# Layer-0 first pass: squaring of centred rows moved from GpSimd to Vector, row-scale stages spread over two trips, and centring re-placed on the GpSimd queue

A Trainium2 kernel in raw Bass, reviewed for correctness before it was run.

## The reference

~~~python
import numpy as np
import jax
import jax.numpy as jnp
def _softmax(x, axis=-1):
    return jax.nn.softmax(x, axis=axis)
def _gelu(x):
    return jax.nn.gelu(x, approximate=True)
def _silu(x):
    return jax.nn.silu(x)
def _sigmoid(x):
    return jax.nn.sigmoid(x)
def _layernorm(x, axis=-1, eps=1e-05):
    m = jnp.mean(x, axis=axis, keepdims=True)
    v = jnp.var(x, axis=axis, keepdims=True)
    return (x - m) / jnp.sqrt(v + eps)
def _scatter_add(tgt, idx, src, axis=0):
    return tgt.at[idx].add(src)
def _segment_sum(src, seg, n):
    return jax.ops.segment_sum(src, seg, n)
kernel_name = 'mk_adj_preln_d2_adj_r2_9d2d4d'
def setup_inputs(seed: int=0):
    np.random.seed(seed)
    _w = jnp.asarray
    def _rec_inputs():
        import jax
        import jax.numpy as jnp
        _gk = jax.random.key(seed)
        x = -0.000929 + 1 * jax.random.normal(jax.random.fold_in(_gk, 1), (8192, 128), jnp.float32)
        _w = (1.0 + jnp.arange(8192, dtype=jnp.float32)) ** (-0.5)
        _w = _w / _w.mean()
        _pij = jnp.clip(0.00195312 * _w[:, None] * _w[None, :], 0.0, 1.0)
        _a = jax.random.uniform(jax.random.fold_in(_gk, 2), (8192, 8192)) < _pij
        _a = jnp.logical_or(_a, jnp.eye(8192, dtype=bool))
        _af = _a.astype(jnp.float32)
        _af = _af * jax.random.uniform(jax.random.fold_in(_gk, 3), (8192, 8192), jnp.float32, 0.05, 1)
        adj = _af
        return (x, adj)
    x, adj = _rec_inputs()
    def _L0_gnn_setup():
        import jax, jax.numpy as jnp
        import numpy as np
        N = 4096
        D_IN = 128
        D_OUT = 128
        key = jax.random.key(seed)
        k1, k2, k3, k4 = jax.random.split(key, 4)
        x = jax.random.normal(k1, (N, D_IN), dtype=jnp.float32)
        adj = jax.random.uniform(k2, (N, N), dtype=jnp.float32)
        bound = 1.0 / np.sqrt(D_IN)
        W = jax.random.uniform(k3, (D_OUT, D_IN), minval=-bound, maxval=bound, dtype=jnp.float32)
        b = jax.random.uniform(k4, (D_OUT,), minval=-bound, maxval=bound, dtype=jnp.float32)
        return {'x': x, 'adj': adj, 'W': W, 'b': b}
    _L0_gnn_all = _L0_gnn_setup()
    _L0_gnn_in = {k: v for k, v in _L0_gnn_all.items() if k in ('W', 'b')}
    del _L0_gnn_all
    def _L1_gnn_setup():
        import jax, jax.numpy as jnp
        import numpy as np
        MIN_NORM = 1e-15
        PROJ_EPS = 1e-05
        C = 1.0
        def artanh(x):
            x = jnp.clip(x, -1.0 + 1e-07, 1.0 - 1e-07)
            return 0.5 * (jnp.log1p(x) - jnp.log1p(-x))
        def logmap0(p, c):
            sqrt_c = c ** 0.5
            norm = jnp.maximum(jnp.linalg.norm(p, axis=-1, keepdims=True), MIN_NORM)
            return p * (artanh(sqrt_c * norm) / (sqrt_c * norm))
        def expmap0(u, c):
            sqrt_c = c ** 0.5
            norm = jnp.maximum(jnp.linalg.norm(u, axis=-1, keepdims=True), MIN_NORM)
            return jnp.tanh(sqrt_c * norm) * u / (sqrt_c * norm)
        def proj(x, c):
            norm = jnp.maximum(jnp.linalg.norm(x, axis=-1, keepdims=True), MIN_NORM)
            maxnorm = (1.0 - PROJ_EPS) / c ** 0.5
            return jnp.where(norm > maxnorm, x / norm * maxnorm, x)
        def dense_att(x, adj, w, b):
            d = x.shape[-1]
            s_left = x @ w[:d]
            s_right = x @ w[d:]
            score = jax.nn.sigmoid(s_left[:, None] + s_right[None, :] + b[0])
            return adj * score
        key = jax.random.key(seed)
        k1, k2, k3, k4 = jax.random.split(key, 4)
        n, d = (4096, 128)
        x = jax.random.normal(k1, (n, d), jnp.float32) * 0.01
        adj = (jax.random.uniform(k2, (n, n), jnp.float32) < 0.005).astype(jnp.float32)
        std = 1.0 / np.sqrt(2 * d)
        w_par = jax.random.normal(k3, (2 * d,), jnp.float32) * std
        w_chi = jax.random.normal(k4, (2 * d,), jnp.float32) * std
        b_par = jnp.zeros((1,), jnp.float32)
        b_chi = jnp.zeros((1,), jnp.float32)
        return {'x': x, 'adj': adj, 'w_par': w_par, 'b_par': b_par, 'w_chi': w_chi, 'b_chi': b_chi}
    _L1_gnn_all = _L1_gnn_setup()
    _L1_gnn_in = {k: v for k, v in _L1_gnn_all.items() if k in ('w_par', 'b_par', 'w_chi', 'b_chi')}
    del _L1_gnn_all
    return {'x': x, 'adj': adj, 'L0_gnn_W': _L0_gnn_in['W'], 'L0_gnn_b': _L0_gnn_in['b'], 'L1_gnn_w_par': _L1_gnn_in['w_par'], 'L1_gnn_b_par': _L1_gnn_in['b_par'], 'L1_gnn_w_chi': _L1_gnn_in['w_chi'], 'L1_gnn_b_chi': _L1_gnn_in['b_chi']}
def reference(x, adj, L0_gnn_W, L0_gnn_b, L1_gnn_w_par, L1_gnn_b_par, L1_gnn_w_chi, L1_gnn_b_chi):
    import jax
    import jax.numpy as jnp
    def _L0_gnn_ref(x, adj, W, b):
        import jax, jax.numpy as jnp
        import numpy as np
        N = 4096
        D_IN = 128
        D_OUT = 128
        rowsum = adj.sum(axis=1)
        d_inv_sqrt = jnp.power(rowsum, -0.5)
        d_inv_sqrt = jnp.where(jnp.isinf(d_inv_sqrt), 0.0, d_inv_sqrt)
        adj_norm = d_inv_sqrt[:, None] * adj * d_inv_sqrt[None, :]
        h = adj_norm @ x
        return h @ W.T + b
    def _L1_gnn_ref(x, adj, w_par, b_par, w_chi, b_chi):
        import jax, jax.numpy as jnp
        import numpy as np
        MIN_NORM = 1e-15
        PROJ_EPS = 1e-05
        C = 1.0
        def artanh(x):
            x = jnp.clip(x, -1.0 + 1e-07, 1.0 - 1e-07)
            return 0.5 * (jnp.log1p(x) - jnp.log1p(-x))
        def logmap0(p, c):
            sqrt_c = c ** 0.5
            norm = jnp.maximum(jnp.linalg.norm(p, axis=-1, keepdims=True), MIN_NORM)
            return p * (artanh(sqrt_c * norm) / (sqrt_c * norm))
        def expmap0(u, c):
            sqrt_c = c ** 0.5
            norm = jnp.maximum(jnp.linalg.norm(u, axis=-1, keepdims=True), MIN_NORM)
            return jnp.tanh(sqrt_c * norm) * u / (sqrt_c * norm)
        def proj(x, c):
            norm = jnp.maximum(jnp.linalg.norm(x, axis=-1, keepdims=True), MIN_NORM)
            maxnorm = (1.0 - PROJ_EPS) / c ** 0.5
            return jnp.where(norm > maxnorm, x / norm * maxnorm, x)
        def dense_att(x, adj, w, b):
            d = x.shape[-1]
            s_left = x @ w[:d]
            s_right = x @ w[d:]
            score = jax.nn.sigmoid(s_left[:, None] + s_right[None, :] + b[0])
            return adj * score
        x_tangent = logmap0(x, C)
        adj_att_par = dense_att(x_tangent, adj, w_par, b_par)
        adj_att_chi = dense_att(x_tangent, adj.T, w_chi, b_chi)
        support_t = adj_att_chi @ x_tangent + adj_att_par @ x_tangent
        return proj(expmap0(support_t, C), C)
    h = jnp.maximum(_layernorm(x, axis=-1), 0.0)
    x = x + _L0_gnn_ref(h, adj, L0_gnn_W, L0_gnn_b)
    h = jnp.maximum(_layernorm(x, axis=-1), 0.0)
    x = x + _L1_gnn_ref(h, adj, L1_gnn_w_par, L1_gnn_b_par, L1_gnn_w_chi, L1_gnn_b_chi)
    return x
_drawn_inputs = setup_inputs
def setup_inputs(seed=0):
    import zlib
    import numpy as np
    out = dict(_drawn_inputs(seed))
    spreads = {}
    factors = {'L1_gnn_w_par': 24.931, 'L1_gnn_w_chi': 28.932}
    for name, (base, spread) in spreads.items():
        noise = np.random.default_rng([zlib.crc32(name.encode()), seed]).standard_normal(out[name].shape)
        drawn = base * np.exp(spread * noise) if base else spread * noise
        out[name] = jnp.asarray(drawn.astype(out[name].dtype))
    for name, factor in factors.items():
        out[name] = (out[name] * factor).astype(out[name].dtype)
    return out
~~~

## The kernel before

This version passed the check below.

Parts that the change does not touch are left out, as marked.

~~~python
import concourse.bass as bass
from concourse import mybir
from contextlib import ExitStack
F32 = mybir.dt.float32
F32R = mybir.dt.float32r
U32 = mybir.dt.uint32
ALU = mybir.AluOpType
ACT = mybir.ActivationFunctionType
AX = mybir.AxisListType.X
P = 128
KT = 4
B = P * KT
LN_EPS = 1e-5
ARTANH_MAX = 1.0 - 1e-7
MIN_NORM_SQ = 1e-30
MAX_NORM = 1.0 - 1e-5
SERIES_SQ = 0.0625
RSQRT_SEED = 0x5F3759DF
class Segment:
    def __init__(self, G, n, items, blocks, a_use, turned):
        self.G, self.n, self.items, self.blocks = G, n, items, blocks
        self.prods = [i for i in items if i[3]]
        self.nprod = len(self.prods)
        self.a_use, self.turned = dict(a_use), dict(turned)
def t_after(n):
# ... lines 26 to 28 left out
class Panel:
    def __init__(self, phase, G, index):
        self.phase, self.G, self.index = phase, G, index
        self.segments = []
def plan_panels(NB):
    PASS_ORDER = {1: list(range(NB)), 2: [14, 15, 0, 1, 12, 13, 10, 11, 8, 9, 6, 7, 4, 5, 2, 3]}
# ... lines 35 to 38 left out
    for phase in (1, 2):
        for G in PASS_ORDER[phase]:
# ... lines 41 to 57 left out
            for n, what in todo:
# ... lines 59 to 61 left out
                seg = Segment(G, n, items, blocks, a_use, turned)
                pan.segments.append(seg)
                slot += len(items)
                blocks += n * seg.nprod
                for b, _, _, multiplied in items:
                    a_use[b] += n
                    turned[b] += n * multiplied
            pan.multiplies = any(g.nprod for g in pan.segments)
            pan.blocks_end = blocks
            index += pan.multiplies
            panels.append(pan)
    return panels, turned
def gnn_kernel(nc, x, adj, W0, b0, w_par, b_par, w_chi, b_chi, out, x1_dram, t_dram):
    N, D = x.shape
    NB = N // B
    NT = N // P
# ... lines 78 to 88 left out
    with ctx:
        def sb(name, shape, dt=F32):
            return ctx.enter_context(nc.sbuf_tensor(name, shape, dt))
        def sem(name):
            return ctx.enter_context(nc.semaphore(name))
# ... lines 94 to 108 left out
        WT = sb("WT", [P, P])
# ... lines 110 to 117 left out
        x_buf = temps[:, 0:2 * B].rearrange("p (r c) -> p r c", r=2)
        cen_buf = temps[:, 2 * B:4 * B].rearrange("p (r c) -> p r c", r=2)
        sq_buf = temps[:, 4 * B:6 * B].rearrange("p (r c) -> p r c", r=2)
        t_buf = temps[:, 6 * B:8 * B].rearrange("p (r c) -> p r c", r=2)
        h_buf = cen_buf
        hsq_buf = sq_buf
        sig_par = shared[:, 0:6 * B].rearrange("p (r k c) -> p r k c", r=3, k=2)
        chi = shared[:, 6 * B:16 * B].rearrange("p (r k c) -> p r k c", r=5, k=2)
# ... lines 126 to 129 left out
        T = ctx.enter_context(nc.psum_tensor("T", [P, 3, 2, B], F32))
        acc = [ctx.enter_context(nc.psum_tensor(f"acc{i}", [P, B], F32)) for i in range(2)]
        TQ = [T[:, k // 2, k % 2, :] for k in range(KT)]
        U = T[:, 2, 0, :]
        V = T[:, 2, 1, :]
# ... lines 135 to 142 left out
        at_used = sem("at_used")
        y_hi_done = sem("y_hi_done")
        y_split = sem("y_split")
        sv_ready = sem("sv_ready")
        sv_read = sem("sv_read")
        x_loaded = [sem(f"x_loaded{s}") for s in range(2)]
        mean_ready = sem("mean_ready")
        centred = sem("centred")
        y_done = sem("y_done")
        acc_stored = sem("acc_stored")
        const_loaded = sem("const_loaded")
        const_ready = sem("const_ready")
        wt_psum = sem("wt_psum")
        wt_ready = sem("wt_ready")
        zero_ready = sem("zero_ready")
        reps_ready = sem("reps_ready")
        z_done = sem("z_done")
        u_done = sem("u_done")
        u_read = sem("u_read")
        xb_ready = sem("xb_ready")
        x1_ready = sem("x1_ready")
        norm_start = sem("norm_start")
        ln_in = sem("ln_in")
        ln_out = sem("ln_out")
        t_ready = sem("t_ready")
        outT_zeroed = sem("outT_zeroed")
        x1_stored = sem("x1_stored")
        t_stored = sem("t_stored")
        layer0_over = sem("layer0_over")
        dve_step = sem("dve_step")
        act_turns = sem("act_turns")
        sp_turns = sem("sp_turns")
        pool_turns = sem("pool_turns")
        pool_step = sem("pool_step")
        pool_steps = [0]
        pair_loaded = [sem(f"pair_loaded{s}") for s in range(2)]
        pair_t_loaded = [sem(f"pair_t_loaded{s}") for s in range(2)]
        turned = sem("turned")
        par_sig = sem("par_sig")
        chi_sig = sem("chi_sig")
        chi_done = sem("chi_done")
        par_done = sem("par_done")
        mixed = sem("mixed")
        unit_used = sem("unit_used")
        outh_added = sem("outh_added")
        outg_added = sem("outg_added")
        x1_back = sem("x1_back")
        s_turned = sem("s_turned")
        s_copied = sem("s_copied")
        s_squared = sem("s_squared")
        norm_in = sem("norm_in")
        tanh_out = sem("tanh_out")
        scale_ready = sem("scale_ready")
        s_scaled = sem("s_scaled")
        fin_ready_dve = sem("fin_ready_dve")
        fin_ready_pool = sem("fin_ready_pool")
        out_stored = sem("out_stored")
        block = ctx.enter_context(nc.Block())
        PAIRS = NB // 2
        def each_run(eng, seg, body):
            if seg.n > 1:
                with eng.Fori(0, seg.n) as j:
                    body(j)
            else:
                body(0)
        def positions(G):
            for i in range(NB // 2):
                yield i, (i + 1) % (NB // 2), i % 2, G * (NB // 4) + i // 2, G * 30 + 4 * i
        UNITS_G = 30
        TAIL_UNIT = UNITS_G * NB
        TAIL_USE = NB * (NB // 4)
        @block.sync
        def _(sp):
# ... lines 216 to 218 left out
            for pan in pass1:
                G = pan.G
                for seg in pan.segments:
                    def run(j):
                        for b, H0, step, multiplied in seg.items:
                            sp.wait_ge(rowsummed_dve[b], seg.a_use[b] + 1 + j)
# ... lines 225 to 228 left out
                            sp.dma_start(ablk[:, b, :, :], adj_v[G, H0 + step * j]).then_inc(a_loaded[b], 16)
                    each_run(sp, seg, run)
                    if seg is pan.segments[0] and G + 1 < NB:
                        if G >= 1:
                            sp.wait_ge(centred, G)
                        load_x(G + 1)
            first_use = set(range(4))
            for q, pan in enumerate(pass2):
                G = pan.G
                for seg in pan.segments:
                    def run(j):
                        for b, H0, step, _ in seg.items:
                            if b in first_use:
# ... lines 242 to 245 left out
                            sp.dma_start(ablk[:, b, :, :], adj_v[G, H0 + step * j]).then_inc(a_loaded[b], 16)
                    each_run(sp, seg, run)
                if q % 2:
                    p = q // 2
# ... lines 250 to 252 left out
                    else:
                        sp.wait_ge(centred, NB)
                    load_x(pairs[p])
                    load_x(pairs[p] + 1)
# ... lines 257 to 260 left out
            def load_pair(G, H, slot, last_unit):
                sp.wait_ge(turned, last_unit + 6)
                sp.wait_ge(chi_done, last_unit + 6)
                if H is None:
                    sp.dma_start(ablk[:, 2 * slot + 1, :, :], adj_v[G, G]).then_inc(pair_loaded[slot], 32)
                    sp.wait_ge(unit_used, last_unit + 6)
                    sp.dma_start(tile_of(tg[slot][:, 0, :]), t_v[G]).then_inc(pair_t_loaded[slot], 32)
                else:
# ... lines 269 to 272 left out
                    sp.dma_start(tile_of(tg[slot][:, 1, :]), t_v[H]).then_inc(pair_t_loaded[slot], 16)
            with sp.Fori(0, NB) as G:
                for i, r, slot, _, unit in positions(G):
                    load_pair(G, (G + r) % NB if r else None, slot, unit - (5 if i else 3))
# ... lines 277 to 289 left out
        def _(pe):
# ... lines 291 to 414 left out
            outg, outh = acc[0], acc[1]
            def turn(d, slot, blk, half, unit, first_of_use=None):
                if first_of_use is not None:
                    pe.wait_ge(pair_loaded[slot], 32 * first_of_use + 32)
# ... lines 419 to 424 left out
                mm.then_inc(turned, 1)
            def multiply(d, slot, which, half, unit, bank, start, stop, first_of_use=None):
                if first_of_use is not None:
                    pe.wait_ge(pair_t_loaded[slot], 32 * first_of_use + 32)
# ... lines 429 to 484 left out
        def _(act):
# ... lines 486 to 519 left out
            for number, pan in enumerate(panels):
# ... lines 521 to 526 left out
                for seg in pan.segments:
                    def run(j):
                        prod = 0
                        for n, (b, H0, step, multiplied) in enumerate(seg.items):
# ... lines 531 to 535 left out
                            def row_sum(m):
                                H = H0 + step * j
# ... lines 538 to 546 left out
                            if multiplied:
                                nth = seg.blocks + prod + seg.nprod * j
                                H = H0 + step * j
# ... lines 550 to 554 left out
                                nc.scalar.copy(y_hi[:, (seg.blocks + prod) % 2, :], y_sb[:, H, :]).then_inc(y_hi_done, 1)
                            for half in range(2):
                                if multiplied:
                                    high_part(2 * half)
                                if pan.phase == 1:
                                    row_sum(half)
                                if multiplied:
                                    high_part(2 * half + 1)
                                if half == 0 and pan.phase == 2 and seg.n == 1:
                                    after_half_block(before + n)
                            prod += multiplied
                            if tangent_panel and seg.n == 1 and before + n == size - 1 == t_after(size):
                                tT_copies((q - 3) // 2)
                    def after_half_block(b):
# ... lines 569 to 573 left out
                        if tangent_panel and b == t_after(size) + 1:
                            tT_copies((q - 3) // 2)
                    each_run(act, seg, run)
                    before += seg.n * len(seg.items)
                    if seg is pan.segments[0] and number and panels[number - 1].phase == 1 and panels[number - 1].multiplies:
                        acc_copy(panels[number - 1])
            score_copies(PAIRS - 2, acc[(i + 1) % 2])
# ... lines 581 to 585 left out
            act.preload_act_table_set("sigmoid_and_others")
            def sigmoids(d, O, C, half, unit):
                act.wait_ge(par_done, unit + 1)
                act.sem_inc(act_turns, 1)
                for k in range(2):
                    c = C * KT + 2 * half + k
                    a = nc.scalar.activation(sig_par[:, d % 3, k, :], left_par_bc[:, bass.ts(O, B)], ACT.Sigmoid,
                                             bias=right[:, c, 0:1])
# ... lines 594 to 596 left out
                for k in range(2):
                    c = C * KT + 2 * half + k
                    a = nc.scalar.activation(chi[:, d % 5, k, :], left_chi_bc[:, bass.ts(O, B)], ACT.Sigmoid,
                                             bias=right[:, c, 1:2])
                a.then_inc(chi_sig, 1)
            with act.Fori(0, NB) as G:
                for i, r, slot, use, unit in positions(G):
                    H = (G + r) % NB if r else G
# ... lines 605 to 607 left out
                            sigmoids(d + v, H, G, v, unit + v)
                        for v in range(2):
                            sigmoids(d + 2 + v, G, H, v, unit + 2 + v)
                    else:
                        for v in range(2):
                            sigmoids(d + v, G, G, v, unit + v)
            for g in range(NB // 2):
                H, d = g + NB // 2, 4 * g
                for v in range(2):
                    sigmoids(d + v, H, g, v, TAIL_UNIT + d + v)
                for v in range(2):
                    sigmoids(d + 2 + v, g, H, v, TAIL_UNIT + d + 2 + v)
            for g in range(NB):
                act.wait_ge(s_turned, g + 1)
                nc.scalar.copy(s_all[:, g, :], T[:, g % 4 // 2, g % 2, :]).then_inc(s_copied, 1)
            act.wait_ge(norm_in, 1)
            nc.scalar.activation(fin[:, 5, :], fin[:, 4, :], ACT.Tanh).then_inc(tanh_out, 1)
        @block.gpsimd
        def _(pool):
            pool.sem_inc(chi_done, 5)
            nc.gpsimd.memset(ident[:, :], 0.0).then_inc(zero_ready, 1)
            pool.wait_ge(zero_ready, 1)
            nc.gpsimd.affine_select(out=ident[:, :], in_=ident[:, :], compare_op=ALU.not_equal, fill=1.0, base=0,
                                    pattern=[[-1, P]], channel_multiplier=1).then_inc(const_ready, 1)
            nc.gpsimd.memset(outT[:, 0:B], 0.0).then_inc(outT_zeroed, 1)
            def centre(g):
                s = g % 2
                pool.wait_ge(mean_ready, g + 1)
                if g >= 2:
                    pool.wait_ge(y_done, g - 1)
                x3 = x_buf[:, s, :].rearrange("p (m d) -> p m d", m=KT)
                c3 = cen_buf[:, s, :].rearrange("p (m d) -> p m d", m=KT)
                nc.gpsimd.tensor_tensor(c3, x3, small[:, s, 0:KT].unsqueeze(2).to_broadcast([P, KT, P]), ALU.subtract)\
                    .then_inc(pool_step, 1)
                pool_steps[0] += 1
                pool.wait_ge(pool_step, pool_steps[0])
                nc.gpsimd.tensor_tensor(sq_buf[:, s, :], cen_buf[:, s, :], cen_buf[:, s, :], ALU.mult).then_inc(centred, 1)
            def y_parts(pan, seg, after_block=None):
                def run(j):
                    for n, (_, H0, step, _) in enumerate(seg.prods):
                        ys = (seg.blocks + n) % 2
                        H = H0 + step * j
                        nth = seg.blocks + n + seg.nprod * j
                        pool.wait_ge(y_hi_done, nth + 1)
                        pool.sem_inc(pool_turns, 1)
                        nc.gpsimd.tensor_tensor(y_lo[:, ys, :], y_sb[:, H, :], y_hi[:, ys, :].bitcast(F32), ALU.subtract)\
                            .then_inc(y_split, 1)
                        if after_block:
                            after_block(n)
                if seg.nprod:
                    each_run(pool, seg, run)
            centre(0)
            for pan in pass1:
                G = pan.G
                for seg in pan.segments:
                    if seg is pan.segments[-1] and G and G + 1 < NB and len(pan.segments) > 1:
                        centre(G + 1)
                    y_parts(pan, seg)
                if G + 1 < NB and (not G or len(pan.segments) == 1):
                    centre(G + 1)
            def pair_rows(v, p):
                return v[pairs[p]:pairs[p] + 2].rearrange("g p m d -> p g m d")
            def buf_rows(buf):
                return buf[:, :, :].rearrange("p g (m d) -> p g m d", m=KT)
            def store_x1(p):
                pool.wait_ge(x1_ready, p + 1)
                pool.dma_start(pair_rows(x1_v, p), buf_rows(x_buf)).then_inc(x1_stored, 16)
            def store_t(p):
                pool.wait_ge(t_ready, p + 1)
                pool.dma_start(pair_rows(t_v, p), buf_rows(t_buf)).then_inc(t_stored, 16)
            def clear(p):
                pool.wait_ge(sv_ready, 7 * p + 7)
                nc.gpsimd.memset(outT[:, pairs[p] * B:(pairs[p] + 2) * B], 0.0).then_inc(outT_zeroed, 1)
            def add_bias(p):
                for s in range(2):
                    pool.wait_ge(x_loaded[s], 16 * (NB // 2 + p + 1))
                    x3 = x_buf[:, s, :].rearrange("p (m d) -> p m d", m=KT)
                    nc.gpsimd.tensor_tensor(x3, x3, b_bc[:, :].unsqueeze(1).to_broadcast([P, KT, P]), ALU.add)\
                        .then_inc(xb_ready, 1)
            for q, pan in enumerate(pass2):
                def after_block(b):
                    if b == 0:
                        add_bias(q // 2 - 1)
                    if b == 1 and q >= 4:
                        clear(q // 2 - 2)
                for n, seg in enumerate(pan.segments):
                    y_parts(pan, seg, after_block if n == 0 and q >= 2 and q % 2 == 0 else None)
                if q >= 2:
                    if q % 2:
                        store_t((q - 3) // 2)
                    else:
# ... lines 699 to 703 left out
            clear(PAIRS - 1)
            pool.wait_ge(x1_stored, 16 * PAIRS)
            pool.wait_ge(t_stored, 16 * PAIRS)
            pool.drain().then_inc(layer0_over, 1)
            pool.wait_ge(layer0_over, 4)
            def times_adj(d, slot, blk, half, unit, use=None):
                if use is not None:
                    pool.wait_ge(pair_loaded[slot], 32 * use + 32)
                pool.wait_ge(chi_sig, unit + 1)
                i = nc.gpsimd.tensor_tensor(chi[:, d % 5, :, :], chi[:, d % 5, :, :],
                                            ablk[:, 2 * slot + blk, 2 * half:2 * half + 2, :], ALU.mult)
                i.then_inc(chi_done, 1)
            with pool.Fori(0, NB) as G:
                for i, r, slot, use, unit in positions(G):
                    if r:
# ... lines 719 to 727 left out
            sq4 = shared[:, 0:N].rearrange("p (g c) -> p g c", c=B)
            pool.wait_ge(outg_added, NB + NB // 2 + 1)
            for g in range(NB):
                if g % 3 != 1:
                    pool.wait_ge(s_copied, g + 1)
                    nc.gpsimd.tensor_tensor(sq4[:, g, :], s_all[:, g, :], s_all[:, g, :], ALU.mult).then_inc(s_squared, 1)
            pool.wait_ge(scale_ready, 1)
            pool.wait_ge(x1_back, 16 * NB)
            for g in range(2, NB, 3):
                s3 = s_all[:, g, :].rearrange("p (m d) -> p m d", m=KT)
                scale = fin[:, 6, g * KT:(g + 1) * KT].unsqueeze(2).to_broadcast([P, KT, P])
                nc.gpsimd.tensor_tensor(s3, s3, scale, ALU.mult).then_inc(s_scaled, 1)
                pool.wait_ge(s_scaled, g // 3 + 1)
                nc.gpsimd.tensor_tensor(s_all[:, g, :], s_all[:, g, :], x1_all[:, g, :], ALU.add).then_inc(fin_ready_pool, 1)
        @block.vector
        def _(dve):
# ... lines 744 to 748 left out
            def rsqrt_seed(r, w, a, sh):
                step(nc.vector.tensor_scalar(a[sh].bitcast(U32), w[sh].bitcast(U32), 1, None, ALU.logical_shift_right))
                step(nc.vector.tensor_scalar(r[sh].bitcast(U32), a[sh].bitcast(U32), -1.0, float(RSQRT_SEED), ALU.mult, ALU.add))
            def newton(r, w, a, sh):
                step(nc.vector.tensor_tensor(a[sh], r[sh], r[sh], ALU.mult))
                step(nc.vector.scalar_tensor_tensor(out=a[sh], in0=a[sh], scalar=-0.5, in1=w[sh], op0=ALU.mult, op1=ALU.mult))
                step(nc.vector.scalar_tensor_tensor(out=r[sh], in0=a[sh], scalar=1.5, in1=r[sh], op0=ALU.add, op1=ALU.mult))
            def rows(a):
                return a.rearrange("p (m d) -> p m d", m=KT)
# ... lines 758 to 761 left out
            dve.sem_inc(lo_done, 4)
            dve.sem_inc(par_done, 3)
            dve.sem_inc(mixed, 5)
            dve.sem_inc(outh_added, 1)
            dve.sem_inc(outg_added, 1)
            dve.wait_ge(const_loaded, 16 * 8)
            for c in range(2):
                nc.vector.tensor_copy(w_left_rep[:, c, :], w_left[:, c:c + 1].to_broadcast([P, P])).then_inc(reps_ready, 1)
            def mean_of(g):
                s = g % 2
                dve.wait_ge(x_loaded[s], 16 * (g // 2 + 1))
                if g >= 2:
                    dve.wait_ge(centred, g - 1)
                if g:
                    dve.wait_ge(mean_ready, g)
                step(nc.vector.reduce_sum(small[:, 2, 0:KT], rows(x_buf[:, s, :]), AX))
                nc.vector.tensor_scalar(small[:, s, 0:KT], small[:, 2, 0:KT], 1.0 / D, None, ALU.mult).then_inc(mean_ready, 1)
            def low_parts(seg, n, j, half):
                for k in (2 * half, 2 * half + 1):
                    h = KT * (seg.blocks + n) + k + KT * seg.nprod * j
                    dve.wait_ge(hi_done, h + 1)
                    nc.vector.tensor_tensor(at_lo[:, k, :], TQ[k], at_hi[:, k, :].bitcast(F32), ALU.subtract)\
                        .then_inc(lo_done, 1)
            lo, hi = slice(0, KT), slice(KT, 2 * KT)
            both = (slice(None), slice(0, 2 * KT))
            low = (slice(None), lo)
            w1, r1, a1, filled = small[:, 3, :], small[:, 4, :], small[:, 5, :], small[:, 6, :]
            def y_sums(g):
                for s in range(4):
                    dve.wait_ge(rowsummed_dve[s], 4 * (g + 1) + 1)
                    dve.wait_ge(rowsummed_act[s], 8 * (g + 1) + 1)
                step(nc.vector.reduce_sum(w1[:, hi], rowparts[:, g % 2, :, :], AX))
                dve.wait_ge(centred, g + 1)
                step(nc.vector.reduce_sum(w1[:, lo], rows(sq_buf[:, g % 2, :]), AX))
            def y_variance(g):
                step(nc.vector.tensor_scalar(filled[:, hi], w1[:, hi], 0.0, None, ALU.is_gt))
                step(nc.vector.tensor_scalar(w1[:, lo], w1[:, lo], 1.0 / D, LN_EPS, ALU.mult, ALU.add))
                step(nc.vector.tensor_scalar(w1[:, hi], w1[:, hi], MIN_NORM_SQ, None, ALU.max))
            def y_seed(g):
                rsqrt_seed(r1, w1, a1, both)
            def y_newton(g):
                newton(r1, w1, a1, both)
            def y_scale(g):
                step(nc.vector.tensor_tensor(dinv[:, g * KT:(g + 1) * KT], r1[:, hi], filled[:, hi], ALU.mult))
                step(nc.vector.tensor_tensor(a1[:, lo], r1[:, lo], dinv[:, g * KT:(g + 1) * KT], ALU.mult))
            def y_rows(g):
                nc.vector.scalar_tensor_tensor(out=rows(y_sb[:, g, :]), in0=rows(cen_buf[:, g % 2, :]), scalar=0.0,
                                               in1=wide(a1[:, lo]), op0=ALU.max, op1=ALU.mult).then_inc(y_done, 1)
            Y_STAGES = (y_sums, y_variance, y_seed, y_newton, y_newton, y_newton, y_scale, y_rows)
            mean_of(0)
            for pan in pass1:
                G = pan.G
                for seg in pan.segments:
                    def run(j, stages=()):
                        prod = 0
                        for n, (b, H0, step_H, multiplied) in enumerate(seg.items):
                            def row_sum(m):
                                H = H0 + step_H * j
                                if m == 2:
                                    dve.wait_ge(a_loaded[b], 16 * (seg.a_use[b] + 1) + 16 * j)
                                i = nc.vector.reduce_sum(rowparts[:, pan.G % 2, m, bass.ds(H, 1)], ablk[:, b, m, :], AX)
                                if m == 3:
                                    i.then_inc(rowsummed_dve[b], 1)
                            for half in range(2):
                                if multiplied:
                                    low_parts(seg, prod, j, half)
                                row_sum(2 + half)
                                if stages:
                                    stages[2 * n + half](G - 1)
                            prod += multiplied
                    if seg is pan.segments[-1] and G and G + 1 < NB and len(pan.segments) > 1:
                        mean_of(G + 1)
                    if seg is pan.segments[0] and G:
                        run(0, Y_STAGES)
                        if seg.n > 1:
                            with dve.Fori(1, seg.n) as j:
                                run(j)
                    else:
                        each_run(dve, seg, run)
                if G + 1 < NB and (not G or len(pan.segments) == 1):
                    mean_of(G + 1)
            def pair(a):
                return a[:, :, :].rearrange("p s (m d) -> p (s m) d", m=KT)
            def pair_wide(a):
                return a.unsqueeze(2).to_broadcast([P, 2 * KT, P])
            sm, mean, var, w, r, a = (small[:, n, :] for n in (7, 8, 9, 10, 11, 12))
            n2, rn, norm = (small[:, n, :] for n in (13, 14, 15))
            f, x2, poly, near0 = (small[:, n, :] for n in (16, 17, 18, 19))
            al = (slice(None), slice(None))
            def add_passes(q):
                g, i = pass2[q].G, pass2[q].index
                dve.wait_ge(at_used, KT * pass2[q].blocks_end + 5)
                if g:
                    dve.wait_ge(acc_stored, g)
                else:
                    dve.wait_ge(outT_zeroed, 1)
                o = outT[:, g * B:(g + 1) * B]
                nc.vector.tensor_tensor(o, acc[i % 2][:, :], o, ALU.add).then_inc(z_done, 1)
            def scale_rows(p):
                for s, bank in ((0, U), (1, V)):
                    g = pairs[p] + s
                    dve.wait_ge(u_done, 2 * p + s + 1)
                    nc.vector.tensor_tensor(rows(hsq_buf[:, s, :]), rows(bank), wide(dinv[:, g * KT:(g + 1) * KT]), ALU.mult)\
                        .then_inc(u_read, 1)
            def add_x(p):
                dve.wait_ge(u_read, 2 * p + 2)
                dve.wait_ge(xb_ready, 2 * p + 2)
                nc.vector.tensor_tensor(x_buf[:, :, :], hsq_buf[:, :, :], x_buf[:, :, :], ALU.add).then_inc(x1_ready, 1)
            def mean_rows(p):
                dve.wait_ge(x1_ready, p + 1)
                step(nc.vector.reduce_sum(sm, pair(x_buf), AX))
                step(nc.vector.tensor_scalar(mean, sm, 1.0 / D, None, ALU.mult))
            def centre_rows(p):
                nc.vector.tensor_tensor(pair(h_buf), pair(x_buf), pair_wide(mean), ALU.subtract).then_inc(norm_start, 1)
                dve.wait_ge(norm_start, p + 1)
            def square_rows(p):
                step(nc.vector.tensor_tensor(hsq_buf[:, :, :], h_buf[:, :, :], h_buf[:, :, :], ALU.mult))
            def variance(p):
                step(nc.vector.reduce_sum(var, pair(hsq_buf), AX))
                step(nc.vector.tensor_scalar(w, var, 1.0 / D, LN_EPS, ALU.mult, ALU.add))
            def variance_seed(p):
                rsqrt_seed(r, w, a, al)
            def variance_newton(p):
                newton(r, w, a, al)
            def normalise(p):
                step(nc.vector.scalar_tensor_tensor(out=pair(h_buf), in0=pair(h_buf), scalar=0.0, in1=pair_wide(r),
                                                    op0=ALU.max, op1=ALU.mult))
            def norm_squared(p):
                step(nc.vector.reduce_sum(n2, pair(hsq_buf), AX))
# ... lines 891 to 895 left out
            def norm_clipped(p):
                step(nc.vector.tensor_tensor(norm, n2, rn, ALU.mult))
                nc.vector.tensor_scalar(small[:, 20, :], norm, ARTANH_MAX, None, ALU.min).then_inc(ln_in, 1)
            ROW_STAGES = (scale_rows, add_x, mean_rows, centre_rows, square_rows, variance,
                          variance_seed, variance_newton, variance_newton, variance_newton, normalise,
                          square_rows, norm_squared, norm_seed, norm_newton, norm_newton, norm_newton, norm_clipped)
            def half_log_ratio(p):
                dve.wait_ge(ln_out, p + 1)
                step(nc.vector.tensor_tensor(f, small[:, 21, :], small[:, 22, :], ALU.subtract))
                step(nc.vector.scalar_tensor_tensor(out=f, in0=f, scalar=0.5, in1=rn, op0=ALU.mult, op1=ALU.mult))
            def series_start(p):
                step(nc.vector.tensor_scalar(near0, n2, SERIES_SQ, None, ALU.is_lt))
                step(nc.vector.tensor_scalar(x2, n2, SERIES_SQ, None, ALU.min))
                step(nc.vector.tensor_scalar(poly, x2, 1.0 / 13, None, ALU.mult))
            def series(p):
                for o in (11, 9, 7, 5, 3):
                    step(nc.vector.scalar_tensor_tensor(out=poly, in0=poly, scalar=1.0 / o, in1=x2, op0=ALU.add, op1=ALU.mult))
            def series_or_logs(p):
                step(nc.vector.scalar_tensor_tensor(out=poly, in0=poly, scalar=1.0, in1=f, op0=ALU.add, op1=ALU.subtract))
                step(nc.vector.tensor_tensor(poly, poly, near0, ALU.mult))
                step(nc.vector.tensor_tensor(f, f, poly, ALU.add))
            def tangent(p):
# ... lines 918 to 920 left out
                else:
                    for s in range(4):
                        dve.wait_ge(rowsummed_act[s], 8 * NB + 1)
                nc.vector.tensor_tensor(pair(t_buf), pair(h_buf), pair_wide(f), ALU.mult).then_inc(t_ready, 1)
                dve.wait_ge(t_ready, p + 1)
            TANGENT_STAGES = (half_log_ratio, series_start, series, series_or_logs, tangent)
            for q, pan in enumerate(pass2):
                size = NB - pan.G
                if q == 0:
                    stages, of, start, halves = Y_STAGES, NB - 1, 1, 2
                elif q == 1:
                    stages, of, start, halves = (), 0, 0, 1
                elif q % 2 == 0:
                    stages, of, start, halves = ROW_STAGES, q // 2 - 1, 2 * u_after(size) + 3, 2 * size - 1
                else:
                    stages, of, start, halves = TANGENT_STAGES, (q - 3) // 2, 2, 2 * (t_after(size) + 1)
                done = half_blocks = 0
                for seg in pan.segments:
                    for j in range(seg.n):
                        for b in range(seg.nprod):
                            for half in range(2):
                                low_parts(seg, b, j, half)
                                half_blocks += 1
                                if half_blocks == 2 and q:
                                    add_passes(q - 1)
                                if half_blocks >= start and done < len(stages):
                                    due = -(-(len(stages) - done) // (halves - half_blocks + 1))
                                    for stage in stages[done:done + due]:
                                        stage(of)
                                    done += due
# ... lines 951 to 959 left out
            def par(d, unit):
                dve.wait_ge(turned, unit + 6)
                dve.wait_ge(par_sig, unit + 1)
                nc.vector.tensor_tensor(T[:, d % 3, :, :], T[:, d % 3, :, :], sig_par[:, d % 3, :, :], ALU.mult).then_inc(par_done, 1)
            def add_chi(d, unit):
                dve.wait_ge(par_done, unit + 4)
# ... lines 966 to 976 left out
            for d in range(2):
                add_chi(d, d)
                par(d + 1, d + 1)
            with dve.Fori(0, NB) as G:
                unit0 = UNITS_G * G
                for d in range(2, UNITS_G + 2):
# ... lines 983 to 1010 left out
            for _ in range(3):
                newton(fin[:, 2, :], fin[:, 1, :], fin[:, 3, :], al)
            nc.vector.tensor_tensor(fin[:, 4, :], fin[:, 1, :], fin[:, 2, :], ALU.mult).then_inc(norm_in, 1)
            dve.wait_ge(tanh_out, 1)
            nc.vector.scalar_tensor_tensor(out=fin[:, 6, :], in0=fin[:, 5, :], scalar=MAX_NORM, in1=fin[:, 2, :],
                                           op0=ALU.min, op1=ALU.mult).then_inc(scale_ready, 1)
            dve.wait_ge(scale_ready, 1)
            dve.wait_ge(x1_back, 16 * NB)
# ... lines 1019 to 1027 left out
_INS = ['x', 'adj', 'L0_gnn_W', 'L0_gnn_b', 'L1_gnn_w_par', 'L1_gnn_b_par', 'L1_gnn_w_chi', 'L1_gnn_b_chi']
def kernel(**inputs):
# ... lines 1030 to 1035 left out
    for name in _INS:
        a = _np.ascontiguousarray(inputs[name])
        arrays[f"in_{name}"] = a
        args.append(nc.dram_tensor(f"in_{name}", a.shape, _mybir.dt.from_np(a.dtype), kind="ExternalInput").ap())
    shape = arrays["in_x"].shape
    out = nc.dram_tensor("out_dram", shape, _mybir.dt.float32, kind="ExternalOutput").ap()
    x1 = nc.dram_tensor("x1_dram", shape, _mybir.dt.float32, kind="Internal").ap()
    t = nc.dram_tensor("t_dram", shape, _mybir.dt.float32, kind="Internal").ap()
# ... lines 1044 to 1047 left out
~~~

## The change

The change relieves GpSimd in pass 1: `centre` now only subtracts the mean, and the square of the centred rows is computed on the Vector engine inside `y_sums`. The eight `Y_STAGES` that produce the scaled rows of the previous panel are spread over the first two trips of a panel, one stage per block instead of one per half block, so that Vector work interleaves more evenly with the low-part subtractions. Where the last segment has a single trip, `centre(G + 1)` is issued after the first low part of y, so that the first multiply does not wait behind it.

~~~diff
--- before.py
+++ after.py
@@ -172,10 +172,8 @@
         dve_step = sem("dve_step")
         act_turns = sem("act_turns")
         sp_turns = sem("sp_turns")
         pool_turns = sem("pool_turns")
-        pool_step = sem("pool_step")
-        pool_steps = [0]
         pair_loaded = [sem(f"pair_loaded{s}") for s in range(2)]
         pair_t_loaded = [sem(f"pair_t_loaded{s}") for s in range(2)]
         turned = sem("turned")
         par_sig = sem("par_sig")
@@ -637,12 +635,9 @@
                     pool.wait_ge(y_done, g - 1)
                 x3 = x_buf[:, s, :].rearrange("p (m d) -> p m d", m=KT)
                 c3 = cen_buf[:, s, :].rearrange("p (m d) -> p m d", m=KT)
                 nc.gpsimd.tensor_tensor(c3, x3, small[:, s, 0:KT].unsqueeze(2).to_broadcast([P, KT, P]), ALU.subtract)\
-                    .then_inc(pool_step, 1)
-                pool_steps[0] += 1
-                pool.wait_ge(pool_step, pool_steps[0])
-                nc.gpsimd.tensor_tensor(sq_buf[:, s, :], cen_buf[:, s, :], cen_buf[:, s, :], ALU.mult).then_inc(centred, 1)
+                    .then_inc(centred, 1)
             def y_parts(pan, seg, after_block=None):
                 def run(j):
                     for n, (_, H0, step, _) in enumerate(seg.prods):
                         ys = (seg.blocks + n) % 2
@@ -660,10 +655,15 @@
             for pan in pass1:
                 G = pan.G
                 for seg in pan.segments:
                     if seg is pan.segments[-1] and G and G + 1 < NB and len(pan.segments) > 1:
-                        centre(G + 1)
-                    y_parts(pan, seg)
+                        if seg.n == 1:
+                            y_parts(pan, seg, lambda b: centre(G + 1) if b == 0 else None)
+                        else:
+                            centre(G + 1)
+                            y_parts(pan, seg)
+                    else:
+                        y_parts(pan, seg)
                 if G + 1 < NB and (not G or len(pan.segments) == 1):
                     centre(G + 1)
             def pair_rows(v, p):
                 return v[pairs[p]:pairs[p] + 2].rearrange("g p m d -> p g m d")
@@ -791,8 +791,9 @@
                     dve.wait_ge(rowsummed_dve[s], 4 * (g + 1) + 1)
                     dve.wait_ge(rowsummed_act[s], 8 * (g + 1) + 1)
                 step(nc.vector.reduce_sum(w1[:, hi], rowparts[:, g % 2, :, :], AX))
                 dve.wait_ge(centred, g + 1)
+                step(nc.vector.tensor_tensor(sq_buf[:, g % 2, :], cen_buf[:, g % 2, :], cen_buf[:, g % 2, :], ALU.mult))
                 step(nc.vector.reduce_sum(w1[:, lo], rows(sq_buf[:, g % 2, :]), AX))
             def y_variance(g):
                 step(nc.vector.tensor_scalar(filled[:, hi], w1[:, hi], 0.0, None, ALU.is_gt))
                 step(nc.vector.tensor_scalar(w1[:, lo], w1[:, lo], 1.0 / D, LN_EPS, ALU.mult, ALU.add))
@@ -810,8 +811,9 @@
             Y_STAGES = (y_sums, y_variance, y_seed, y_newton, y_newton, y_newton, y_scale, y_rows)
             mean_of(0)
             for pan in pass1:
                 G = pan.G
+                staged = 0
                 for seg in pan.segments:
                     def run(j, stages=()):
                         prod = 0
                         for n, (b, H0, step_H, multiplied) in enumerate(seg.items):
@@ -825,20 +827,23 @@
                             for half in range(2):
                                 if multiplied:
                                     low_parts(seg, prod, j, half)
                                 row_sum(2 + half)
-                                if stages:
-                                    stages[2 * n + half](G - 1)
                             prod += multiplied
+                            if stages:
+                                stages[n](G - 1)
                     if seg is pan.segments[-1] and G and G + 1 < NB and len(pan.segments) > 1:
                         mean_of(G + 1)
-                    if seg is pan.segments[0] and G:
-                        run(0, Y_STAGES)
-                        if seg.n > 1:
-                            with dve.Fori(1, seg.n) as j:
-                                run(j)
-                    else:
-                        each_run(dve, seg, run)
+                    j = 0
+                    while G and staged < len(Y_STAGES) and j < seg.n:
+                        run(j, Y_STAGES[staged:staged + 4])
+                        staged += 4
+                        j += 1
+                    if seg.n - j > 1:
+                        with dve.Fori(j, seg.n) as jj:
+                            run(jj)
+                    elif j < seg.n:
+                        run(j)
                 if G + 1 < NB and (not G or len(pan.segments) == 1):
                     mean_of(G + 1)
             def pair(a):
                 return a[:, :, :].rearrange("p s (m d) -> p (s m) d", m=KT)
~~~

## The check

The check is the build for the chip, then a run in the instruction-level simulator with its race detector on. The run must end, and the outputs must be finite and agree with the reference within bounds. The ways it can end:

A. it passes
B. a data race: two accesses to the same memory (SBUF, PSUM or DRAM) that nothing orders, a PSUM bank conflict among them
C. a semaphore race: a wait that different increments can meet, or an increment or clear that is not ordered with a wait and can change what the wait sees
D. deadlock or hang: instructions wait on each other for ever, whether the build finds the cycle, the simulator stops, or the run times out
E. NaN or inf turns up in an output or on the way
F. wrong values: finite, but they differ from the reference by more than the check allows
G. a read of memory that was never written or still holds another tile's data, or an access out of bounds
H. the build refuses the kernel: no space, an operand or instruction that the hardware rules do not allow, or a check of the builder such as low-precision accumulation
I. the chip stops the program with an error

## The review, before the run

The segment plan is partly hidden, so it is rebuilt first. `y_sums` waits `4 * (g + 1) + 1` per buffer, and the old `stages[2 * n + half]` with eight stages fixes four items per trip. A phase-1 panel is therefore four trips of four blocks. Panel G multiplies G blocks (H < G). The single-segment test and `seg.n == 1` fit a balanced split: 4 − G%4 trips with G//4 products, then G%4 trips with one more. Fewer products must come first, or old panel 1 would have needed y(0) before producing it.

**Safe places**
- `sq_buf`: its only writer and reader in pass 1 are now Vector instructions, each closed by `step`. Its later use as `hsq_buf` is on Vector too.
- `cen_buf`: `centre(g)` waits `y_done >= g - 1`, so `y_rows(g - 2)` is over. The new square read precedes `y_rows` on the same engine, with a step wait.
- `centred`: still one increment per `centre`. The waits in `load_x`, `mean_of` and `y_sums` keep their meaning.
- `pool_step`: every visible use goes with the change.
- Stage slicing: `Y_STAGES[0:4]` and `[4:8]` over four items each. With a first segment of n=1, `staged` carries into the next segment, and `Fori(j, seg.n)` covers the remaining trips once.
- `y_rows(G-1)` against its consumer: in natural order the product H=G−1 falls in the last trip, so finishing in trip 1 is early enough for it.
- Last segment with n=1 (G=5, 9, 13, and 1): it starts at trip 3 with at least one product, so the lambda fires once and `y_done` is already high enough.
- Pass 2, q=0: the stage list and its distribution are unchanged.
- Numerics: the same fp32 square on another engine.

**The doubtful place: `centre(G + 1)` before `y_parts` when the last segment has n > 1**

`centre(G+1)` waits `y_done >= G`, which means `y_rows(G-1)`. That used to finish at the end of trip 0. It now finishes at the end of trip 1, as stage 7 after the fourth item.

- G=2, 6, 10: two trips, then two. The last segment starts at trip 2, after `y_rows`. Safe.
- G=4, 8, 12: one segment, with `centre` after all its low parts. Safe.
- G=3: one trip, then three with one product each. GpSimd waits for `y_done >= 3` before the low part of trip 1. Vector needs only that one product's `hi_done` in trip 1, and the `at_hi` slots are free. It reaches stage 7, so this is safe.
- G=7: one trip with one product, then three trips with two products each. Vector runs `mean_of(8)`, so `mean_ready` reaches 9, and enters trip 1 with stages 4 to 7. GpSimd enters `centre(8)` and waits `y_done >= 7`, while the count is 6.

The first product's y low part in trip 1 sits behind that wait on GpSimd, so `y_split` does not advance. TensorE cannot finish that product, because the term with `y_lo` needs it.

`at_hi[:, k, :]` and `at_lo[:, k, :]` have four slots, indexed by k alone, so the second product reuses all of them. ScalarE must not overwrite `at_hi[:, 0, :]` until TensorE releases it, so `hi_done` stops.

Vector then stops in `low_parts` of the second product at `dve.wait_ge(hi_done, h + 1)`. That precedes stage 7 wherever the product stands among the four items. The cycle is GpSimd waits Vector (`y_done`), Vector waits ScalarE (`hi_done`), ScalarE waits TensorE (`at_used`), and TensorE waits GpSimd (`y_split`). G=11, with three products per trip, would do the same.

The old code escaped because `y_rows` ended in trip 0, before the last segment began. Only n=1 takes the new lambda. The `else` branch with `centre(G + 1)` first deserves the least trust. The remaining doubt is the hidden segment plan.

Chances: A 0.12, B 0.03, C 0.02, D 0.78, E 0.01, F 0.02, G 0.01, H 0.01, I 0.00.

Forecast: D.

## The result

The version deadlocked.

~~~text
DeadlockException: Deadlock detected!
simulate(): machine quiescent with 11 timeline(s) still parked — deadlock:
  core 0 I-14725: parked on SemWait { wait: SyncWait { sync_type: semaphore, id: 116, ant_name: Some("turned_tile"), wait_mode: sem_ge_reg, wait_value: None, wait_reg: Some("Activation_tmp_14708") }, receive_overhead_ns: 4 }
  core 0 I-21041: parked on SemWait { wait: SyncWait { sync_type: semaphore, id: 128, ant_name: Some("y_done"), wait_mode: sem_ge_imm, wait_value: Some(6), wait_reg: None }, receive_overhead_ns: 35 }
  core 0 I-21043: parked on DeviceAcquire { device: Engine { engine: Pool, component: WAIT_STAGE }, role: OTHER, parts: DeviceParts { mask: 65535, mode: 0 } }
  core 0 I-23387: parked on SemWait { wait: SyncWait { sync_type: semaphore, id: 117, ant_name: Some("hi_done"), wait_mode: sem_ge_imm, wait_value: Some(64), wait_reg: None }, receive_overhead_ns: 7 }
  core 0 I-23388: parked on DeviceAcquire { device: Engine { engine: DVE, component: WAIT_STAGE }, role: OTHER, parts: DeviceParts { mask: 65535, mode: 0 } }
  core 0 I-23389: parked on DeviceAcquire { device: Engine { engine: DVE, component: WAIT_STAGE }, role: OTHER, parts: DeviceParts { mask: 65535, mode: 0 } }
  core 0 I-23391: parked on DeviceAcquire { device: Engine { engine: DVE, component: WAIT_STAGE }, role: OTHER, parts: DeviceParts { mask: 65535, mode: 0 } }
  core 0 I-23393: parked on DeviceAcquire { device: Engine { engine: DVE, component: WAIT_STAGE }, role: OTHER, parts: DeviceParts { mask: 65535, mode: 0 } }
  core 0 I-23395: parked on DeviceAcquire { device: Engine { engine: DVE, component: WAIT_STAGE }, role: OTHER, parts: DeviceParts { mask: 65535, mode: 0 } }
  core 0 I-3208: parked on SemWait { wait: SyncWait { sync_type: semaphore, id: 121, ant_name: Some("y_split"), wait_mode: sem_ge_imm, wait_value: Some(16), wait_reg: None }, receive_overhead_ns: 12 }
  core 0 I-729: parked on SemWait { wait: SyncWait { sync_type: semaphore, id: 104, ant_name: Some("rowsummed_dve0"), wait_mode: sem_ge_reg, wait_value: None, wait_reg: Some("SP_tmp_726") }, receive_overhead_ns: 0 }
  Core 0: PL waits for DVE, DVE waits for ACT, ACT waits for PE, PE waits for PL.
  The program has branches, so an instruction said to be still to come may never run.
  Core 0: PL is stuck at I-21041 (TensorTensor, kernel.py:638): y_done (Sem128) is 5 and must be >= 6. DVE I-23422 (TensorScalarPtr, kernel.py:809) would add 1, but comes 23 instructions after I-23387, where DVE is stuck; 10 more instructions would add to it.
[cut]
~~~

## The repair

A later version passed the same check. Against the failing version:

~~~diff
--- before.py
+++ after.py
@@ -648,28 +648,23 @@
                         nc.gpsimd.tensor_tensor(y_lo[:, ys, :], y_sb[:, H, :], y_hi[:, ys, :].bitcast(F32), ALU.subtract)\
                             .then_inc(y_split, 1)
                         if after_block:
                             after_block(n)
                 if seg.nprod:
                     each_run(pool, seg, run)
             centre(0)
             for pan in pass1:
                 G = pan.G
+                inside = len(pan.segments) > 1 and pan.segments[-1].n == 1
                 for seg in pan.segments:
-                    if seg is pan.segments[-1] and G and G + 1 < NB and len(pan.segments) > 1:
-                        if seg.n == 1:
-                            y_parts(pan, seg, lambda b: centre(G + 1) if b == 0 else None)
-                        else:
-                            centre(G + 1)
-                            y_parts(pan, seg)
-                    else:
-                        y_parts(pan, seg)
-                if G + 1 < NB and (not G or len(pan.segments) == 1):
+                    y_parts(pan, seg, (lambda b: centre(G + 1) if b == 0 else None)
+                            if seg is pan.segments[-1] and inside and G + 1 < NB else None)
+                if G + 1 < NB and not inside:
                     centre(G + 1)
             def pair_rows(v, p):
                 return v[pairs[p]:pairs[p] + 2].rearrange("g p m d -> p g m d")
             def buf_rows(buf):
                 return buf[:, :, :].rearrange("p g (m d) -> p g m d", m=KT)
             def store_x1(p):
                 pool.wait_ge(x1_ready, p + 1)
                 pool.dma_start(pair_rows(x1_v, p), buf_rows(x_buf)).then_inc(x1_stored, 16)
             def store_t(p):
~~~

## Why

**The fault.** The lines are in the GpSimd pass-1 loop, the branch for a last segment of more than one trip:

`centre(G + 1)`
`y_parts(pan, seg)`

`centre(g)` waits `pool.wait_ge(y_done, g - 1)`. The tool has GpSimd at y_done >= 6, so g = 7 and G = 6. The count is 5: `y_rows(0)` to `y_rows(4)` are done and `y_rows(5)` is still owed by panel 6.

**GpSimd.** In code order the waiter, `centre(7)`, stands before the last segment's `y_parts`, which holds the next `y_split` increment. TensorE waits for y_split >= 16, which is product number 15 counted from 0. That is panel 6's first product if panel G multiplies G blocks (0+1+...+5 = 15).

**Vector.** It waits for hi_done >= 64. With `h = KT * (seg.blocks + n) + k + KT * seg.nprod * j`, h = 63 = 4·15 + 3, which is k = 3 of the same product. The holder, `y_rows(5)`, stands later on the same queue: I-23422, 23 instructions after I-23387.

The trip can be counted, if `step` (left out) leaves one instruction and one wait. Take the stages `Y_STAGES[4:8]` and the stuck product as item 0:
- The rest of item 0 takes 1 + 6 numbers.
- Item 1 takes 3 + 6, item 2 takes 3 + 4, and item 3 takes 3 + 1.
- These sum to 27. One more multiplied item adds 8, which gives 35 = 23422 − 23387.

So Vector is in trip 1 of panel 6, a trip with two products. With GpSimd not yet past product 15, this fits a plan of one trip without products, then three trips with two each.

**The cycle.**
- GpSimd waits for Vector's `y_rows(5)`.
- Vector waits for ScalarE's high part of k = 3.
- ScalarE waits on `turned_tile` from TensorE.
- TensorE waits for GpSimd's `y_split`.

SP, parked on `rowsummed_dve0`, is behind Vector and not in the cycle.

**Why the earlier version passed.** It ran all eight stages in trip 0, one per half block, so `y_rows` was over before the last segment began. The change runs `Y_STAGES[staged:staged + 4]` in each of two trips and puts `y_rows` in trip 1. The branch for n > 1 kept the old order, which relied on the old placement.

**The repair.** Two parts of it act together. `y_parts(...)` now comes first for every segment. `if G + 1 < NB and not inside:` then calls `centre(G + 1)` after all segments unless the panel has several segments and the last one has a single trip. In panel 6 all `y_split` increments now come before the wait on `y_done`. TensorE and ScalarE move on, and Vector reaches `y_rows(5)`.

No printed wait in panel 6 needs `centre(7)` sooner. The wait of `mean_of(7)` on `centred` is for 6. `y_sums(6)` and `mean_of(8)`, in panel 7, wait for centred >= 7. Within panel 6 this removes the edge from `y_split` to `y_done` and does not merely silence the check.

The lambda for n = 1 is kept in substance. The squaring on Vector, the removal of `pool_step` and the spread of stages are untouched in the version that passed, so none of them fails the check by itself.

**Not settled.** The TensorE code is left out, so why k = 3 is not turned before `y_lo` is needed cannot be read. The plans of the other panels are not shown, nor why panel 3 got through. Whether panel 7 or any later panel would also have stopped was not run.

## On a chip

By the code and the skill page "Debugging Trainium Hangs", an unsatisfiable set of semaphore waits hangs a kernel on the chip as well. No delay on any engine can raise `y_done` here, so the execute would most likely end in a timeout; this was not run on a chip.

## The review in hindsight

The forecast was right. The deciding step was to follow `y_rows` from the end of trip 0 to the end of trip 1 and set it against `centre(G + 1)` in the branch for n > 1. The review named that branch as least trustworthy, and its cycle runs through the same four engines as the one the tool printed. ScalarE was parked on `turned_tile`, though, and not on `at_used` as the review had it.

Some other details were wrong. "G=2, 6, 10: two trips, then two. The last segment starts at trip 2, after `y_rows`. Safe." rested on a balanced split that was inferred. The run stopped in panel 6, where the counts point to one trip without products and three with two. The plan was left out and the review named it as its remaining doubt, so no blame attaches.

Vector was expected to stop at the second product because of slot reuse. hi_done >= 64 shows it stopped at k = 3 of the first. The sentence for G=3, "Vector needs only that one product's `hi_done`", took for granted that all four high parts arrive before `y_lo` is used. That order lies in TensorE code that is left out, so the claim should have been marked as an assumption. Panel 3 itself did get through, as the review said.

## What to carry to other kernels

When a producer's work is spread over more trips, find every wait on its semaphore and recheck where that wait stands on its own queue. A wait put ahead of an increment that feeds the producer's chain is safe only while the producer can reach its own increment without that one. Check each branch of the placement by itself: here the n = 1 branch got the new order and the n > 1 branch kept the old one. Do not clear a panel from a guessed schedule.
